# A change to a kernel

A Trainium2 kernel in Tile for eight cores. Each change is traced through the code before it is run; then its result is given, and at the end why.

## The inputs

From the reference program:

~~~python
kernel_name = 'mk_seq_postln_d1_jaxref_r4_c38f5d'
~~~

The reference program's inputs, by name, type and shape, before any split over the cores:

~~~text
L0_attn_q: bfloat16 [8, 1024, 256]
L0_attn_in_proj_weight: bfloat16 [768, 256]
L0_attn_in_proj_bias: bfloat16 [768]
L0_attn_out_w: bfloat16 [256, 256]
L0_attn_out_b: bfloat16 [256]
L0_attn_rel_pe: bfloat16 [129, 16]
L0_ffn_w1: bfloat16 [1024, 256]
L0_ffn_b1: bfloat16 [1024]
L0_ffn_w2: bfloat16 [256, 1024]
L0_ffn_b2: bfloat16 [256]
~~~

## The kernel

This version passes the check below. Lines that stand in the diff are not repeated here, as marked.

~~~python
from concourse import bass, mybir
BF = mybir.dt.bfloat16
F32 = mybir.dt.float32
# ... lines 4 to 12 stand in the diff
    nc = tc.nc
    out = outs[0]
    x_d = ins["L0_attn_q"]
    from contextlib import ExitStack
# ... lines 17 to 55 stand in the diff
                                fill=1.0, base=0, channel_multiplier=1)
        hm = cst.tile([128, 8], F32, name="hm")
        nc.gpsimd.memset(hm[:], 1.0)
        nc.gpsimd.affine_select(out=hm[:], in_=hm[:], pattern=[[-16, 8]], compare_op=ALU.is_ge,
# ... lines 60 to 65 stand in the diff
            nc.gpsimd.affine_select(out=rs[:], in_=rs[:], pattern=[[-16, 2], [0, 8], [-1, 16]],
                                    compare_op=ALU.not_equal, fill=1.0, base=-32 * rg, channel_multiplier=1)
        m8 = cst.tile([128, 32, 8], BF, name="m8")
        nc.gpsimd.memset(m8[:], 1.0)
        nc.gpsimd.affine_select(out=m8[:], in_=m8[:], pattern=[[0, 32], [-16, 8]], compare_op=ALU.is_ge,
                                fill=0.0, base=0, channel_multiplier=1)
        nc.gpsimd.affine_select(out=m8[:], in_=m8[:], pattern=[[0, 32], [16, 8]], compare_op=ALU.is_ge,
                                fill=0.0, base=15, channel_multiplier=-1)
        seld = cst.tile([128, 4, 32], BF, name="seld")
# ... lines 75 to 198 stand in the diff
        al1 = cst.tile([128, 8], F32, name="al1")
        al2 = cst.tile([128, 2], F32, name="al2")
# ... lines 201 to 327 stand in the diff
            for t in range(2):
                nc.vector.bn_stats(out=st[:, t, :], in_=src[:, t, :])
            for t in range(2):
                nc.vector.bn_aggr(out=mv[:, t, :], in_=st[:, t, :])
            ve = wrk.tile([128, 2], F32, tag="ve", name="ve")
            rstd = wrk.tile([128, 2], F32, tag="rstd", name="rstd")
            nc.gpsimd.tensor_scalar(out=ve[:], in0=mv[:, :, 1], scalar1=EPS, scalar2=None, op0=ALU.add)
            nc.gpsimd.tensor_tensor(out=rstd[:], in0=ve[:], in1=halfc[:], op=ALU.pow)
# ... lines 336 to 392 stand in the diff
~~~

## The check

Each version is built for the chip and then run in the instruction-level simulator with its race detector on. The run must end, and the outputs must be finite and agree with the reference within bounds. A version can fail by a data race, a semaphore race, a deadlock, NaN or inf, wrong values, a read of memory that it has not written, or a refusal by the build. The simulator fills memory that was never written with NaN and refuses most reads of bytes that still belong to an earlier tile. Tile gives a tile its slot at its first write; tiles of one tag take their slots in the order in which the code first writes them, while other ready work may be reordered; a deadlock over slots is found when the kernel is built. The race detector takes semaphore waits and drains, with what follows from them, as order. Queue order serves between TensorE's matmuls and transposes, except in the row-tile case below; on another engine it does not order a compute instruction's write after an earlier compute instruction's read, whatever the distance. It also counts as data races, when nothing orders them, two engines on one PSUM bank and 32-partition quadrant, reads included; two matmuls from different row tiles of one tiling mode into one bank and quadrant; and two Pool instructions in which different Q7 cores both read or both write the same 16 partitions, the cores being counted from each operand's start partition. A wait on an engine's compute instruction covers its earlier compute instructions. Most reads of SBUF or PSUM bytes last written under another tensor's name are refused, padding included.

## Change 1, to the kernel above

~~~diff
--- before.py
+++ after.py
@@ -4,9 +4,11 @@
 ACT = mybir.ActivationFunctionType
 ALU = mybir.AluOpType
 AX = mybir.AxisListType
+ET = mybir.EngineType
 NCH = 4
 EPS = 1e-5
 SHIFT = 32.0
+LAG = 3
 def input_shard_spec():
     return {"L0_attn_q": (("core_a", "core_b", "hbm"), None, None)}
 def kernel(tc, ins, outs):
@@ -17,39 +19,42 @@
     with ExitStack() as ctx:
         cst = ctx.enter_context(tc.tile_pool(name="cst", bufs=1))
         wrk = ctx.enter_context(tc.tile_pool(name="wrk", bufs=2))
-        ppool = ctx.enter_context(tc.tile_pool(name="pp", bufs=5))
+        ppool = ctx.enter_context(tc.tile_pool(name="pp", bufs=6))
         ps = ctx.enter_context(tc.tile_pool(name="ps", bufs=3, space=bass.MemoryType.PSUM))
         pso = ctx.enter_context(tc.tile_pool(name="pso", bufs=1, space=bass.MemoryType.PSUM))
+        ctx.enter_context(tc.manual_schedule(engines={ET.PE, ET.Activation, ET.DVE, ET.Pool, ET.SP}))
+        def S(dt=F32, shape=(128, 2, 512)):
+            return ps.tile(list(shape), dt, tag="S", name="S")
+        def MI(dt=F32, shape=(128, 512)):
+            return pso.tile(list(shape), dt, tag="MI", name="MI")
         xn_t = cst.tile([128, 8, 256], BF, name="xn_t")
         xr = x_d[:, :, :].rearrange("o (t p) e -> p (o t) e", p=128)
         win = cst.tile([128, 6, 256], BF, name="win")
         wr = ins["L0_attn_in_proj_weight"][:, :].rearrange("(t p) e -> p t e", p=128)
+        bin_d = ins["L0_attn_in_proj_bias"]
+        pe_d = ins["L0_attn_rel_pe"]
+        binq = cst.tile([128, 6], BF, name="binq")
+        pe2 = cst.tile([2, 8, 16], BF, name="pe2")
+        pe_n = cst.tile([128, 16], BF, name="pe_n")
+        bv = cst.tile([128, 256], BF, name="bv")
+        wo_n = cst.tile([128, 2, 256], BF, name="wo_n")
+        w1_n = cst.tile([128, 8, 256], BF, name="w1_n")
+        w2_n = cst.tile([128, 2, 1024], BF, name="w2_n")
+        b1 = cst.tile([128, 8], BF, name="b1")
+        b2 = cst.tile([128, 256], BF, name="b2")
+        wo_p = cst.tile([128, 2, 16, 32], BF, name="wo_p")
+        nc.scalar.dma_start(out=win[:, 0:3:2, :], in_=wr[:, 0:3:2, :])
         nc.sync.dma_start(out=xn_t[:, 0:4, :], in_=xr[:, 0:4, :])
-        nc.scalar.dma_start(out=win[:], in_=wr)
         nc.sync.dma_start(out=xn_t[:, 4:8, :], in_=xr[:, 4:8, :])
-        binq = cst.tile([128, 6], BF, name="binq")
-        bin_d = ins["L0_attn_in_proj_bias"]
         nc.scalar.dma_start(out=binq[:], in_=bin_d[:].rearrange("(t p) -> p t", p=128), allow_slow_non_contiguous=True)
-        pe_d = ins["L0_attn_rel_pe"]
-        edge = cst.tile([128, 2], BF, name="edge")
-        for i, r in enumerate((0, 128)):
-            for h in range(8):
-                nc.gpsimd.dma_start(out=edge[16 * h:16 * h + 16, i:i + 1],
-                                    in_=pe_d[r:r + 1, :].rearrange("o d -> d o"), allow_slow_non_contiguous=True)
-        pe_n = cst.tile([128, 16], BF, name="pe_n")
-        nc.scalar.dma_start(out=pe_n[:], in_=pe_d[0:128, :])
-        bv = cst.tile([128, 256], BF, name="bv")
-        nc.scalar.dma_start(out=bv[:], in_=bin_d[512:768].partition_broadcast(128))
-        wo_n = cst.tile([128, 2, 256], BF, name="wo_n")
-        nc.sync.dma_start(out=wo_n[:], in_=ins["L0_attn_out_w"][:, :].rearrange("(t p) e -> p t e", p=128))
-        w1_n = cst.tile([128, 8, 256], BF, name="w1_n")
-        nc.sync.dma_start(out=w1_n[:], in_=ins["L0_ffn_w1"][:, :].rearrange("(t p) e -> p t e", p=128))
-        w2_n = cst.tile([128, 2, 1024], BF, name="w2_n")
-        nc.sync.dma_start(out=w2_n[:], in_=ins["L0_ffn_w2"][:, :].rearrange("(t p) e -> p t e", p=128))
-        b1 = cst.tile([128, 8], BF, name="b1")
-        nc.sync.dma_start(out=b1[:], in_=ins["L0_ffn_b1"][:].rearrange("(t p) -> p t", p=128), allow_slow_non_contiguous=True)
-        b2 = cst.tile([128, 256], BF, name="b2")
-        nc.sync.dma_start(out=b2[:], in_=ins["L0_ffn_b2"][:].partition_broadcast(128))
+        for i in range(2):
+            nc.scalar.dma_start(out=pe2[i:i + 1, :, :], in_=pe_d[128 * i:128 * i + 1, :].unsqueeze(1).to_broadcast([1, 8, 16]))
+        nc.sync.dma_start(out=pe_n[:], in_=pe_d[0:128, :])
+        nc.sync.dma_start(out=win[:, 4:6, :], in_=wr[:, 4:6, :])
+        nc.sync.dma_start(out=bv[:], in_=bin_d[512:768].partition_broadcast(128))
+        nc.sync.dma_start(out=win[:, 1:4:2, :], in_=wr[:, 1:4:2, :])
+        zt = cst.tile([128, 512], BF, name="zt")
+        nc.vector.memset(zt[:], 0.0)
         ident = cst.tile([128, 128], BF, name="ident")
         nc.gpsimd.memset(ident[:], 0.0)
         nc.gpsimd.affine_select(out=ident[:], in_=ident[:], pattern=[[-1, 128]], compare_op=ALU.not_equal,
@@ -60,6 +65,9 @@
                                 fill=0.0, base=0, channel_multiplier=1)
         nc.gpsimd.affine_select(out=hm[:], in_=hm[:], pattern=[[16, 8]], compare_op=ALU.is_ge,
                                 fill=0.0, base=15, channel_multiplier=-1)
+        vaug = cst.tile([128, 8, 16, 32], BF, name="vaug")
+        nc.vector.memset(vaug[:], 0.0)
+        nc.vector.memset(vaug[:, :, :, 16:17], 1.0)
         rs = cst.tile([128, 2, 8, 16], BF, name="rs")
         nc.gpsimd.memset(rs[:], 0.0)
         for rg in range(4):
@@ -75,124 +83,86 @@
         nc.gpsimd.memset(seld[:], 0.0)
         nc.gpsimd.affine_select(out=seld[:], in_=seld[:], pattern=[[-32, 4], [0, 32]], compare_op=ALU.not_equal,
                                 fill=1.0, base=-16, channel_multiplier=1)
-        vaug = cst.tile([128, 8, 16, 32], BF, name="vaug")
-        nc.gpsimd.memset(vaug[:], 0.0)
-        nc.gpsimd.memset(vaug[:, :, :, 16:17], 1.0)
-        def S(dt=F32, shape=(128, 2, 512)):
-            return ps.tile(list(shape), dt, tag="S", name="S")
-        def MI(dt=F32, shape=(128, 512)):
-            return pso.tile(list(shape), dt, tag="MI", name="MI")
-        def after(a, b):
-            tc.add_manual_dep(a.ins, b.ins.name, mybir.DependencyInfo(mybir.DependencyClass.NoSync, mybir.DependencyReason.DATA),
-                              reason="psum accumulation flags")
-        def chain(mms):
-            for a, b in zip(mms[1:], mms[:-1]):
-                after(a, b)
+        halfc = cst.tile([128, 2], F32, name="halfc")
+        nc.gpsimd.memset(halfc[:], -0.5)
+        nc.gpsimd.memset(wo_p[:], 0.0)
+        nc.sync.dma_start(out=wo_n[:], in_=ins["L0_attn_out_w"][:, :].rearrange("(t p) e -> p t e", p=128))
+        nc.gpsimd.tensor_copy(out=wo_p[:, :, :, 0:16], in_=wo_n[:].rearrange("p t (h d) -> p t h d", d=16))
+        warm = MI()
+        for _ in range(8):
+            nc.tensor.matmul(warm[:], lhsT=zt[:, 0:128], rhs=zt[:], start=True, stop=True)
         winT = cst.tile([128, 2, 768], BF, name="winT")
+        winT4 = winT[:].rearrange("p k (t j) -> p k t j", j=128)
         xT = cst.tile([128, 2, 1024], BF, name="xT")
-        def tr_win(ts):
-            t_ = S(BF, (128, 2048))
-            for n, t in enumerate(ts):
-                for k in range(2):
-                    nc.tensor.transpose(t_[:, (k * len(ts) + n) * 128:(k * len(ts) + n + 1) * 128],
-                                        win[:, t, k * 128:(k + 1) * 128], ident[:])
+        qT = [cst.tile([128, 1024], BF, name=f"qT{h}") for h in range(2)]
+        kT = [[cst.tile([128, 1024], BF, name=f"kT{h}_{v}") for v in range(3)] for h in range(2)]
+        wt = cst.tile([128, 376], BF, name="wt")
+        pepad = cst.tile([16, 392], BF, name="pepad")
+        kb = cst.tile([128, 2, 3], F32, name="kb")
+        qbs, qbds, onorm = {}, {}, {}
+        def tr_win(ts, t_, ev):
             for k in range(2):
                 for n, t in enumerate(ts):
-                    o = (k * len(ts) + n) * 128
-                    nc.scalar.copy(out=winT[:, k, t * 128:(t + 1) * 128], in_=t_[:, o:o + 128])
+                    o = (k * 2 + n) * 128
+                    nc.tensor.transpose(t_[:, o:o + 128], win[:, t, k * 128:(k + 1) * 128], ident[:])
+            d = ts[1] - ts[0]
+            ev(out=winT4[:, :, ts[0]:ts[1] + 1:d, :], in_=t_[:, 0:512].rearrange("p (k n j) -> p k n j", k=2, n=2))
         def tr_x(th):
             t_ = S(BF, (128, 2048))
             for k in range(2):
                 for n in range(4):
                     o = (k * 4 + n) * 128
                     nc.tensor.transpose(t_[:, o:o + 128], xn_t[:, th * 4 + n, k * 128:(k + 1) * 128], ident[:])
+                ev = (nc.vector.tensor_copy, nc.scalar.copy)[k]
+                ev(out=xT[:, k, th * 512:(th + 1) * 512], in_=t_[:, k * 512:(k + 1) * 512])
+        def proj(t, n, dst):
             for k in range(2):
-                nc.vector.tensor_copy(out=xT[:, k, th * 512:(th + 1) * 512], in_=t_[:, k * 512:(k + 1) * 512])
-        tr_win((0, 2))
+                nc.tensor.matmul(dst, lhsT=winT[:, k, t * 128:(t + 1) * 128],
+                                 rhs=xT[:, k, n * 512:(n + 1) * 512], start=(k == 0), stop=(k == 1))
+        def q_evac(h, n, src):
+            nc.vector.tensor_scalar(out=qT[h][:, n * 512:(n + 1) * 512], in0=src,
+                                    scalar1=binq[:, h:h + 1], scalar2=0.25, op0=ALU.add, op1=ALU.mult)
+        def mkqbd(c, h):
+            q_ = wrk.tile([128, 8, 256], BF, tag="qbd", name="qbd", bufs=3)
+            qbds[(c, h)] = q_
+            for g in range(8):
+                nc.vector.tensor_scalar(out=q_[:, g, :], in0=qT[h][:, c * 256:(c + 1) * 256], scalar1=hm[:, g:g + 1],
+                                        scalar2=None, op0=ALU.mult)
+        def mkqb(c, h, rg):
+            if rg == 0:
+                qbs[(c, h)] = wrk.tile([128, 8, 256], BF, tag="qb", name="qb", bufs=3)
+            p_ = MI()
+            for pp in range(2):
+                nc.tensor.matmul(p_[:, pp * 256:(pp + 1) * 256],
+                                 lhsT=rs[32 * rg:32 * rg + 32, pp, :, :].rearrange("p a b -> p (a b)"),
+                                 rhs=qT[h][32 * rg:32 * rg + 32, c * 256:(c + 1) * 256], start=True, stop=True)
+            m8b = m8[:].rearrange("p a b -> p (a b)").unsqueeze(1).to_broadcast([128, 2, 256])
+            nc.vector.tensor_tensor(out=qbs[(c, h)][:, 2 * rg:2 * rg + 2, :], in0=p_[:].rearrange("p (a i) -> p a i", a=2),
+                                    in1=m8b, op=ALU.mult)
+        t_ = S(BF, (128, 2048))
+        tr_win((0, 2), t_, nc.scalar.copy)
         tr_x(0)
         tr_x(1)
-        qT = [cst.tile([128, 1024], BF, name=f"qT{h}") for h in range(2)]
-        kT = [[cst.tile([128, 1024], BF, name=f"kT{h}_{v}") for v in range(3)] for h in range(2)]
-        qbd = [cst.tile([128, 8, 1024], BF, name=f"qbd{h}") for h in range(2)]
-        qbs = {}
-        kb = cst.tile([128, 2, 3], F32, name="kb")
+        e_ = MI()
+        nc.tensor.matmul(e_[:, 0:2], lhsT=pe2[:].rearrange("p h d -> p (h d)"), rhs=ident[0:2, 0:2], start=True, stop=True)
+        edge = cst.tile([128, 2], F32, name="edge")
+        nc.vector.tensor_copy(out=edge[:], in_=e_[:, 0:2])
         for h in range(2):
             nc.vector.tensor_copy(out=kb[:, h, 0:1], in_=binq[:, 2 + h:3 + h])
             for v in range(2):
                 nc.vector.tensor_tensor(out=kb[:, h, 1 + v:2 + v], in0=binq[:, 2 + h:3 + h], in1=edge[:, v:v + 1], op=ALU.add)
-        def proj(t, dst):
-            p_ = S()
-            for n in range(2):
-                for k in range(2):
-                    nc.tensor.matmul(p_[:, n, :], lhsT=winT[:, k, t * 128:(t + 1) * 128],
-                                     rhs=xT[:, k, n * 512:(n + 1) * 512], start=(k == 0), stop=(k == 1))
-            return p_
-        def projq(h):
-            p_ = proj(h, None)
-            nc.vector.tensor_scalar(out=qT[h][:], in0=p_[:].rearrange("p a b -> p (a b)"),
-                                    scalar1=binq[:, h:h + 1], scalar2=0.25, op0=ALU.add, op1=ALU.mult)
-        def projk(h):
-            p_ = proj(2 + h, None)
-            for v in (0, 1, 2):
-                e = nc.scalar if v == 0 else nc.vector
-                if v == 0:
-                    nc.scalar.activation(out=kT[h][v][:], in_=p_[:].rearrange("p a b -> p (a b)"),
-                                         func=ACT.Identity, bias=kb[:, h, v:v + 1], scale=1.0)
-                else:
-                    nc.vector.tensor_scalar(out=kT[h][v][:], in0=p_[:].rearrange("p a b -> p (a b)"),
-                                            scalar1=kb[:, h, v:v + 1], scalar2=None, op0=ALU.add)
-        def mkqbd(h):
-            for g in range(8):
-                nc.vector.tensor_scalar(out=qbd[h][:, g, :], in0=qT[h][:], scalar1=hm[:, g:g + 1], scalar2=None, op0=ALU.mult)
-        def mkqb(c, h):
-            qb = wrk.tile([128, 8, 256], BF, tag="qb", name="qb", bufs=3)
-            qbs[(c, h)] = qb
-            m8b = m8[:].rearrange("p a b -> p (a b)").unsqueeze(1).to_broadcast([128, 2, 256])
-            for t in range(2):
-                p_ = S()
-                for b in range(2):
-                    rg = 2 * t + b
-                    for pp in range(2):
-                        nc.tensor.matmul(p_[:, b, pp * 256:(pp + 1) * 256],
-                                         lhsT=rs[32 * rg:32 * rg + 32, pp, :, :].rearrange("p a b -> p (a b)"),
-                                         rhs=qT[h][32 * rg:32 * rg + 32, c * 256:(c + 1) * 256], start=True, stop=True)
-                for b in range(2):
-                    hh = 2 * (2 * t + b)
-                    nc.vector.tensor_tensor(out=qb[:, hh:hh + 2, :], in0=p_[:, b, :].rearrange("p (a i) -> p a i", a=2),
-                                            in1=m8b, op=ALU.mult)
-        projq(0)
-        projk(0)
-        mkqbd(0)
-        def mkv():
-            for tp in range(4):
-                p_ = S()
-                for b in range(2):
-                    for k in range(2):
-                        nc.tensor.matmul(p_[:, b, 0:256], lhsT=xT[:, k, (2 * tp + b) * 128:(2 * tp + b + 1) * 128],
-                                         rhs=winT[:, k, 512:768], start=(k == 0), stop=(k == 1))
-                for b in range(2):
-                    nc.vector.tensor_tensor(out=vaug[:, 2 * tp + b, :, 0:16],
-                                            in0=p_[:, b, 0:256].rearrange("p (h d) -> p h d", d=16),
-                                            in1=bv[:].rearrange("p (h d) -> p h d", d=16), op=ALU.add)
-        pepad = cst.tile([16, 392], BF, name="pepad")
-        wt = cst.tile([128, 376], BF, name="wt")
-        def mkwt():
-            t_ = MI(BF, (128, 1024))
-            nc.tensor.transpose(t_[0:16, 0:128], pe_n[:], ident[:])
-            nc.vector.tensor_copy(out=pepad[:, 128:256], in_=t_[0:16, 0:128])
-            nc.vector.tensor_copy(out=pepad[:, 0:128], in_=edge[0:16, 0:1].to_broadcast([16, 128]))
-            nc.vector.tensor_copy(out=pepad[:, 256:392], in_=edge[0:16, 1:2].to_broadcast([16, 136]))
-            for r in range(8):
-                nc.sync.dma_start(out=wt[16 * r:16 * r + 16, :], in_=pepad[:, 8 - r:8 - r + 376])
-        mkwt()
-        tr_win((4, 5))
-        mkv()
-        mkqb(0, 0)
-        tr_win((1, 3))
-        projq(1)
-        projk(1)
-        mkqbd(1)
-        mkqb(0, 1)
+        q_ = MI()
+        proj(0, 0, q_[:])
+        q_evac(0, 0, q_[:])
+        k_ = S()
+        for n in range(2):
+            proj(2, n, k_[:, n, :])
+        mkqbd(0, 0)
+        nc.scalar.activation(out=kT[0][2][:, 512:1024], in_=k_[:, 1, :], func=ACT.Identity, bias=kb[:, 0, 2:3], scale=1.0)
+        nc.scalar.activation(out=kT[0][2][:, 0:512], in_=k_[:, 0, :], func=ACT.Identity, bias=kb[:, 0, 2:3], scale=1.0)
+        t_ = S(BF, (128, 2048))
+        tr_win((4, 5), t_, nc.vector.tensor_copy)
+        nc.scalar.activation(out=kT[0][0][:], in_=k_[:].rearrange("p a b -> p (a b)"), func=ACT.Identity, bias=kb[:, 0, 0:1], scale=1.0)
         woT = cst.tile([128, 4, 256], BF, name="woT")
         w1T = cst.tile([128, 2, 1024], BF, name="w1T")
         w2T = cst.tile([128, 8, 256], BF, name="w2T")
@@ -201,127 +171,160 @@
         b1f = cst.tile([128, 8], F32, name="b1f")
         sg1 = cst.tile([128, 8, 256], BF, name="sg1")
         sg2 = cst.tile([128, 2, 1024], BF, name="sg2")
-        wo_p = cst.tile([128, 2, 16, 32], BF, name="wo_p")
-        def mkweights():
+        def mkv(tp):
+            p_ = MI()
+            for b in range(2):
+                for k in range(2):
+                    nc.tensor.matmul(p_[:, b * 256:(b + 1) * 256], lhsT=xT[:, k, (2 * tp + b) * 128:(2 * tp + b + 1) * 128],
+                                     rhs=winT[:, k, 512:768], start=(k == 0), stop=(k == 1))
+            for b in range(2):
+                nc.vector.tensor_tensor(out=vaug[:, 2 * tp + b, :, 0:16],
+                                        in0=p_[:, b * 256:(b + 1) * 256].rearrange("p (h d) -> p h d", d=16),
+                                        in1=bv[:].rearrange("p (h d) -> p h d", d=16), op=ALU.add)
+        def mkwt():
+            t_ = MI(BF, (128, 1024))
+            nc.tensor.transpose(t_[0:16, 0:128], pe_n[:], ident[:])
+            nc.vector.tensor_copy(out=pepad[:, 128:256], in_=t_[0:16, 0:128])
+            nc.vector.tensor_copy(out=pepad[:, 0:128], in_=edge[0:16, 0:1].to_broadcast([16, 128]))
+            nc.vector.tensor_copy(out=pepad[:, 256:392], in_=edge[0:16, 1:2].to_broadcast([16, 136]))
+            for r in range(8):
+                nc.sync.dma_start(out=wt[16 * r:16 * r + 16, :], in_=pepad[:, 8 - r:8 - r + 376])
+            late_loads()
+        def late_loads():
+            nc.sync.dma_start(out=wo_p[:, :, 0, 16:17], in_=ins["L0_attn_out_b"][:].rearrange("(t p o) -> p t o", p=128, o=1),
+                              allow_slow_non_contiguous=True)
+            nc.sync.dma_start(out=w1_n[:], in_=ins["L0_ffn_w1"][:, :].rearrange("(t p) e -> p t e", p=128))
+            nc.sync.dma_start(out=w2_n[:], in_=ins["L0_ffn_w2"][:, :].rearrange("(t p) e -> p t e", p=128))
+            nc.sync.dma_start(out=b1[:], in_=ins["L0_ffn_b1"][:].rearrange("(t p) -> p t", p=128), allow_slow_non_contiguous=True)
+            nc.sync.dma_start(out=b2[:], in_=ins["L0_ffn_b2"][:].partition_broadcast(128))
+        def mktrw(ts):
+            t_ = MI(BF, (128, 1024))
+            tr_win(ts, t_, nc.vector.tensor_copy)
+        def mkq(h, n):
+            q_ = MI()
+            proj(h, n, q_[:])
+            q_evac(h, n, q_[:])
+        def mkk1(n):
+            k_ = MI()
+            proj(3, n, k_[:])
+            sl = slice(n * 512, (n + 1) * 512)
+            nc.vector.tensor_scalar(out=kT[1][0][:, sl], in0=k_[:], scalar1=kb[:, 1, 0:1], scalar2=None, op0=ALU.add)
+            for v in (2, 1):
+                nc.vector.tensor_scalar(out=kT[1][v][:, sl], in0=kT[1][0][:, sl], scalar1=edge[:, v - 1:v], scalar2=None, op0=ALU.add)
+        def mkk0lo():
+            nc.vector.tensor_scalar(out=kT[0][1][:], in0=kT[0][0][:], scalar1=edge[:, 0:1], scalar2=None, op0=ALU.add)
+        def sign_of(dst, src):
+            f = "p a b -> p (a b)"
+            nc.vector.tensor_scalar(out=dst[:].rearrange(f), in0=src[:].rearrange(f), scalar1=3e38, scalar2=1.0, op0=ALU.mult, op1=ALU.min)
+            nc.vector.tensor_scalar(out=dst[:].rearrange(f), in0=dst[:].rearrange(f), scalar1=-1.0, scalar2=None, op0=ALU.max)
+        def prep_al1():
             nc.vector.tensor_reduce(out=al1[:], in_=w1_n[:], axis=AX.X, op=ALU.add, apply_absolute_value=True)
             nc.vector.tensor_scalar(out=al1[:], in0=al1[:], scalar1=1.0 / 256, scalar2=None, op0=ALU.mult)
+            nc.vector.tensor_copy(out=b1f[:], in_=b1[:])
+        def prep_al2():
             nc.vector.tensor_reduce(out=al2[:], in_=w2_n[:], axis=AX.X, op=ALU.add, apply_absolute_value=True)
             nc.vector.tensor_scalar(out=al2[:], in0=al2[:], scalar1=1.0 / 1024, scalar2=None, op0=ALU.mult)
-            nc.vector.tensor_copy(out=b1f[:], in_=b1[:])
-            nc.scalar.activation(out=sg1[:].rearrange("p a b -> p (a b)"), in_=w1_n[:].rearrange("p a b -> p (a b)"), func=ACT.Sign)
-            nc.scalar.activation(out=sg2[:].rearrange("p a b -> p (a b)"), in_=w2_n[:].rearrange("p a b -> p (a b)"), func=ACT.Sign)
+        def scale_sg2():
             for t in range(2):
                 nc.vector.tensor_scalar(out=sg2[:, t, :], in0=sg2[:, t, :], scalar1=al2[:, t:t + 1], scalar2=None, op0=ALU.mult)
-            nc.gpsimd.memset(wo_p[:], 0.0)
-            nc.gpsimd.tensor_copy(out=wo_p[:, :, :, 0:16], in_=wo_n[:].rearrange("p t (h d) -> p t h d", d=16))
-            nc.sync.dma_start(out=wo_p[:, :, 0, 16:17], in_=ins["L0_attn_out_b"][:].rearrange("(t p o) -> p t o", p=128, o=1),
-                              allow_slow_non_contiguous=True)
+        def mkwoT():
             t_ = MI(BF, (128, 1024))
             for q in range(4):
                 for t in range(2):
                     nc.tensor.transpose(t_[:, (q * 2 + t) * 128:(q * 2 + t + 1) * 128],
                                         wo_p[:, t, 4 * q:4 * q + 4, :].rearrange("p a b -> p (a b)"), ident[:])
             nc.vector.tensor_copy(out=woT[:].rearrange("p q e -> p (q e)"), in_=t_[:])
-            for k in range(2):
-                t_ = MI(BF, (128, 1024))
-                for m in range(8):
-                    nc.tensor.transpose(t_[:, m * 128:(m + 1) * 128], sg1[:, m, k * 128:(k + 1) * 128], ident[:])
-                nc.vector.tensor_copy(out=w1T[:, k, :], in_=t_[:])
-            for mh in range(2):
-                t_ = MI(BF, (128, 1024))
-                for m in range(4):
-                    for t in range(2):
-                        nc.tensor.transpose(t_[:, (m * 2 + t) * 128:(m * 2 + t + 1) * 128],
-                                            sg2[:, t, (mh * 4 + m) * 128:(mh * 4 + m + 1) * 128], ident[:])
-                nc.vector.tensor_copy(out=w2T[:, mh * 4:mh * 4 + 4, :].rearrange("p m d -> p (m d)"), in_=t_[:])
-        def sc_far(c, hf, jb, v, w0, w):
-            i0 = c * 256 + w0
-            for t in range(2):
+        def mkw1T(k):
+            t_ = MI(BF, (128, 1024))
+            for m in range(8):
+                nc.tensor.transpose(t_[:, m * 128:(m + 1) * 128], sg1[:, m, k * 128:(k + 1) * 128], ident[:])
+            nc.vector.tensor_copy(out=w1T[:, k, :], in_=t_[:])
+        def mkw2T(mh):
+            t_ = MI(BF, (128, 1024))
+            for m in range(4):
+                for t in range(2):
+                    nc.tensor.transpose(t_[:, (m * 2 + t) * 128:(m * 2 + t + 1) * 128],
+                                        sg2[:, t, (mh * 4 + m) * 128:(mh * 4 + m + 1) * 128], ident[:])
+            nc.vector.tensor_copy(out=w2T[:, mh * 4:mh * 4 + 4, :].rearrange("p m d -> p (m d)"), in_=t_[:])
+        def far_units(c, hf, jb, v, w0, w):
+            def mk(t):
+                def score():
+                    s_ = S()
+                    for b in range(2):
+                        rg = 2 * t + b
+                        nc.tensor.matmul(s_[:, b, 0:2 * w], lhsT=kT[hf][v][32 * rg:32 * rg + 32, jb * 128:(jb + 1) * 128],
+                                         rhs=qbds[(c, hf)][32 * rg:32 * rg + 32, 2 * rg:2 * rg + 2, w0:w0 + w], start=True, stop=True)
+                    p_ = ppool.tile([128, 2, 512], BF, tag="P", name="P")
+                    nc.scalar.activation(out=p_[:, :, 0:2 * w], in_=s_[:, :, 0:2 * w], func=ACT.Exp, bias=-SHIFT)
+                    segs = [(2 * (2 * t + b) + pp, p_[:, b, pp * w:(pp + 1) * w]) for b in range(2) for pp in range(2)]
+                    return [(jb, w0, w, segs)]
+                return score
+            return [mk(0), mk(1)]
+        def near_unit(c, hf, subs):
+            def score():
                 s_ = S()
-                for b in range(2):
-                    rg = 2 * t + b
-                    nc.tensor.matmul(s_[:, b, 0:2 * w], lhsT=kT[hf][v][32 * rg:32 * rg + 32, jb * 128:(jb + 1) * 128],
-                                     rhs=qbd[hf][32 * rg:32 * rg + 32, 2 * rg:2 * rg + 2, i0:i0 + w], start=True, stop=True)
+                n = len(subs)
+                for b, (jb, s, v) in enumerate(subs):
+                    nc.tensor.matmul(s_[:, b, :], lhsT=kT[hf][v][:, jb * 128:(jb + 1) * 128],
+                                     rhs=qbds[(c, hf)][:, :, s * 64:s * 64 + 64], start=True, stop=(v != 0))
+                    if v == 0:
+                        sv = s_[:, b, :].rearrange("p (h i) -> p h i", i=64)
+                        for g in range(8):
+                            o = jb * 128 - (c * 256 + s * 64 + 8 * g) + 184
+                            nc.tensor.matmul(sv[:, :, 8 * g:8 * g + 8], lhsT=wt[:, o:o + 128],
+                                             rhs=qbs[(c, hf)][:, :, s * 64 + 8 * g:s * 64 + 8 * g + 8], start=False, stop=(g == 7))
                 p_ = ppool.tile([128, 2, 512], BF, tag="P", name="P")
-                nc.scalar.activation(out=p_[:, :, 0:2 * w], in_=s_[:, :, 0:2 * w], func=ACT.Exp, bias=-SHIFT)
-                segs = []
-                for b in range(2):
-                    for pp in range(2):
-                        segs.append((2 * (2 * t + b) + pp, p_[:, b, pp * w:(pp + 1) * w]))
-                yield jb, w0, w, segs
-        def sc_near(c, hf, subs):
-            s_ = S()
-            n = len(subs)
-            for b, (jb, s, v) in enumerate(subs):
-                i0 = c * 256 + s * 64
-                nc.tensor.matmul(s_[:, b, :], lhsT=kT[hf][v][:, jb * 128:(jb + 1) * 128],
-                                 rhs=qbd[hf][:, :, i0:i0 + 64], start=True, stop=(v != 0))
-                if v == 0:
-                    sv = s_[:, b, :].rearrange("p (h i) -> p h i", i=64)
-                    for g in range(8):
-                        o = jb * 128 - (i0 + 8 * g) + 184
-                        nc.tensor.matmul(sv[:, :, 8 * g:8 * g + 8], lhsT=wt[:, o:o + 128],
-                                         rhs=qbs[(c, hf)][:, :, s * 64 + 8 * g:s * 64 + 8 * g + 8], start=False, stop=(g == 7))
-            p_ = ppool.tile([128, 2, 512], BF, tag="P", name="P")
-            nc.scalar.activation(out=p_[:, 0:n, :], in_=s_[:, 0:n, :], func=ACT.Exp, bias=-SHIFT)
-            for b, (jb, s, v) in enumerate(subs):
-                yield jb, s * 64, 64, [(h, p_[:, b, h * 64:(h + 1) * 64]) for h in range(8)]
-        def plan(c):
-            near, items = [], []
-            for jb in range(8):
+                nc.scalar.activation(out=p_[:, 0:n, :], in_=s_[:, 0:n, :], func=ACT.Exp, bias=-SHIFT)
+                return [(jb, s * 64, 64, [(h, p_[:, b, h * 64:(h + 1) * 64]) for h in range(8)]) for b, (jb, s, v) in enumerate(subs)]
+            return score
+        def plan(c, hf):
+            near, far = [], []
+            for jb in range(7, -1, -1):
                 if jb == 2 * c - 1:
                     near.append((jb, 0, 0))
-                    items.append(("F", jb, 1, 64, 192))
+                    far += far_units(c, hf, jb, 1, 64, 192)
                 elif jb == 2 * c:
                     near += [(jb, 0, 0), (jb, 1, 0), (jb, 2, 0), (jb, 3, 1)]
                 elif jb == 2 * c + 1:
                     near += [(jb, 0, 2), (jb, 1, 0), (jb, 2, 0), (jb, 3, 0)]
                 elif jb == 2 * c + 2:
                     near.append((jb, 3, 0))
-                    items.append(("F", jb, 2, 0, 192))
+                    far += far_units(c, hf, jb, 2, 0, 192)
                 else:
-                    items.append(("F", jb, 1 if jb < 2 * c else 2, 0, 256))
-            ns = [("N", near[i:i + 2]) for i in range(0, len(near), 2)]
+                    far += far_units(c, hf, jb, 1 if jb < 2 * c else 2, 0, 256)
+            ns = [near_unit(c, hf, near[i:i + 2]) for i in range(0, len(near), 2)]
+            if c == 0:
+                return far[:10] + [u for p in zip(far[10:], ns) for u in p] + ns[len(far) - 10:]
             res = []
-            while items or ns:
-                if items:
-                    res.append(items.pop(0))
-                if ns:
-                    res.append(ns.pop(0))
+            while far or ns:
+                res += far[:2] + ns[:1]
+                far, ns = far[2:], ns[1:]
             return res
-        onorm = {}
-        def attention(c, hf):
-            o_ = pso.tile([128, 2, 256], F32, tag="O", name="O")
-            started = {}
-            pl = plan(c)
-            total = sum(1 for it in pl for _ in range(2 if it[0] == "F" else len(it[1])))
-            cnt = 0
-            for it in pl:
-                gen = sc_far(c, hf, *it[1:]) if it[0] == "F" else sc_near(c, hf, it[1])
-                for jb, w0, w, segs in gen:
-                    cnt += 1
-                    for h, ap in segs:
-                        cg, qd = h % 4, h // 4
-                        mm = nc.tensor.matmul(o_[32 * cg:32 * cg + 32, qd, w0:w0 + w], lhsT=vaug[:, jb, hf * 8 + h, :], rhs=ap,
-                                              start=cg not in started, stop=False, skip_group_check=True)
-                        if cg in started:
-                            after(mm, started[cg])
-                        else:
-                            started[cg] = mm
-            osb = wrk.tile([128, 512], BF, tag="osb", name="osb")
-            nc.vector.tensor_copy(out=osb[:], in_=o_[:].rearrange("p a b -> p (a b)"))
+        class Acc:
+            pass
+        def av(acc, entry):
+            for jb, w0, w, segs in entry:
+                if acc.o is None:
+                    acc.o = pso.tile([128, 2, 256], F32, tag="O", name="O")
+                for h, ap in segs:
+                    cg, qd = h % 4, h // 4
+                    nc.tensor.matmul(acc.o[32 * cg:32 * cg + 32, qd, w0:w0 + w], lhsT=vaug[:, jb, acc.hf * 8 + h, :], rhs=ap,
+                                     start=cg not in acc.started, stop=False, skip_group_check=True)
+                    acc.started.add(cg)
+        def osb_copy(acc):
+            acc.osb = wrk.tile([128, 512], BF, tag="osb", name="osb")
+            nc.vector.tensor_copy(out=acc.osb[:], in_=acc.o[:].rearrange("p a b -> p (a b)"))
+        def normalise(acc):
             d_ = MI()
-            nc.tensor.matmul(d_[:], lhsT=seld[:].rearrange("p a b -> p (a b)"), rhs=osb[:], start=True, stop=True)
+            nc.tensor.matmul(d_[:], lhsT=seld[:].rearrange("p a b -> p (a b)"), rhs=acc.osb[:], start=True, stop=True)
             rec = wrk.tile([128, 512], F32, tag="rec", name="rec")
             nc.vector.reciprocal(out=rec[:], in_=d_[:])
-            on = wrk.tile([128, 2, 256], BF, tag=f"on{hf}", name=f"on{hf}")
-            nc.vector.tensor_tensor(out=on[:].rearrange("p a b -> p (a b)"), in0=osb[:], in1=rec[:], op=ALU.mult)
-            onorm[(c, hf)] = on
+            on = wrk.tile([128, 2, 256], BF, tag=f"on{acc.hf}", name=f"on{acc.hf}")
+            nc.vector.tensor_tensor(out=on[:].rearrange("p a b -> p (a b)"), in0=acc.osb[:], in1=rec[:], op=ALU.mult)
+            onorm[(acc.c, acc.hf)] = on
         hpre = [cst.tile([128, 8, 256], BF, name=f"hpre{c}") for c in range(NCH)]
-        hact = hpre
         xb = [cst.tile([128, 2, 256], F32, name=f"xb{c}") for c in range(NCH)]
-        halfc = cst.tile([128, 2], F32, name="halfc")
-        nc.gpsimd.memset(halfc[:], -0.5)
+        fin = [cst.tile([128, 2, 256], BF, name=f"fin{c}") for c in range(NCH)]
         def layernorm(src, dst):
             st = wrk.tile([128, 2, 6], F32, tag="st", name="st")
             mv = wrk.tile([128, 2, 2], F32, tag="mv", name="mv")
@@ -336,57 +339,148 @@
             for t in range(2):
                 nc.vector.tensor_scalar(out=dst[:, t, :], in0=src[:, t, :], scalar1=mv[:, t, 0:1], scalar2=rstd[:, t:t + 1],
                                         op0=ALU.subtract, op1=ALU.mult)
-        def post(c, last):
+        xns, xnTs = {}, {}
+        def post_y(c):
             y_ = MI()
             yv = y_[:].rearrange("p (t e) -> p t e", t=2)
-            chain([nc.tensor.matmul(yv[:, t, :], lhsT=onorm[(c, q // 2)][:, q % 2, t * 128:(t + 1) * 128], rhs=woT[:, q, :],
-                                    start=(q == 0), stop=(q == 3)) for t in range(2) for q in range(4)])
+            for t in range(2):
+                for q in range(4):
+                    nc.tensor.matmul(yv[:, t, :], lhsT=onorm[(c, q // 2)][:, q % 2, t * 128:(t + 1) * 128], rhs=woT[:, q, :],
+                                     start=(q == 0), stop=(q == 3))
             r_ = wrk.tile([128, 2, 256], F32, tag="r", name="r")
             nc.vector.tensor_tensor(out=r_[:], in0=yv, in1=xn_t[:, 2 * c:2 * c + 2, :], op=ALU.add)
             xn = wrk.tile([128, 2, 256], BF, tag="xn", name="xn")
             layernorm(r_, xn)
             for t in range(2):
                 nc.gpsimd.tensor_tensor(out=xb[c][:, t, :], in0=xn[:, t, :], in1=b2[:], op=ALU.add)
+            xns[c] = xn
+        def post_t(c):
             t_ = MI(BF, (128, 1024))
             for k in range(2):
                 for t in range(2):
                     o = (k * 2 + t) * 128
-                    nc.tensor.transpose(t_[:, o:o + 128], xn[:, t, k * 128:(k + 1) * 128], ident[:])
+                    nc.tensor.transpose(t_[:, o:o + 128], xns[c][:, t, k * 128:(k + 1) * 128], ident[:])
             xnT = wrk.tile([128, 2, 256], BF, tag="xnT", name="xnT")
             nc.vector.tensor_copy(out=xnT[:].rearrange("p a b -> p (a b)"), in_=t_[:, 0:512])
-            for mp in range(4):
-                f_ = S(F32, (128, 512)) if last else MI()
-                chain([nc.tensor.matmul(f_[:, u * 256:(u + 1) * 256], lhsT=w1T[:, k, (2 * mp + u) * 128:(2 * mp + u + 1) * 128],
-                                        rhs=xnT[:, k, :], start=(k == 0), stop=(k == 1)) for u in range(2) for k in range(2)])
-                for u in range(2):
-                    m = 2 * mp + u
-                    nc.vector.tensor_scalar(out=hpre[c][:, m, :], in0=f_[:, u * 256:(u + 1) * 256], scalar1=al1[:, m:m + 1],
-                                            scalar2=b1f[:, m:m + 1], op0=ALU.mult, op1=ALU.add)
-        for c in range(NCH):
-            for hf in range(2):
-                attention(c, hf)
-                if c + 1 < NCH:
-                    mkqb(c + 1, hf)
-                if c == 0 and hf == 0:
-                    mkweights()
-            post(c, c == NCH - 1)
-        fin = [cst.tile([128, 2, 256], BF, name=f"fin{c}") for c in range(NCH)]
-        every = [cst.tile([128, 8, 512], BF, name=f"every{c}") for c in range(NCH)]
-        with tc.collective(replica_groups=[list(range(8))], shared_outs=[e[:] for e in every], sems=NCH) as cc:
-            for c in range(NCH):
-                nc.scalar.activation(out=hact[c][:].rearrange("p a b -> p (a b)"), in_=hpre[c][:].rearrange("p a b -> p (a b)"),
-                                     func=ACT.Gelu)
-                y_ = S(F32, (128, 2, 256))
-                chain([nc.tensor.matmul(y_[:, t, :], lhsT=hact[c][:, m, t * 128:(t + 1) * 128], rhs=w2T[:, m, :],
-                                        start=(m == 0), stop=(m == 7)) for t in range(2) for m in range(8)])
-                r_ = wrk.tile([128, 2, 256], F32, tag="r", name="r")
-                nc.vector.tensor_tensor(out=r_[:], in0=y_[:], in1=xb[c][:], op=ALU.add)
-                layernorm(r_, fin[c])
-                cc.remote_dma_broadcast_einops(every[c][:], fin[c][:].rearrange("p a b -> p (a b)"), remote_sem=cc.sems[c], repeat="R p f -> S p R f")
-            for c in range(NCH):
-                cc.wait_inc(cc.sems[c], 16, acquire=[every[c][:]])
-                for t in range(2):
-                    eng = nc.sync if t == 0 else nc.scalar
-                    tok = c * 256 + t * 128
-                    eng.dma_start(out=out[:, tok:tok + 128, :].rearrange("r p e -> p r e"),
+            xnTs[c] = xnT
+        def ffn1(c, m, dst):
+            for k in range(2):
+                nc.tensor.matmul(dst, lhsT=w1T[:, k, m * 128:(m + 1) * 128], rhs=xnTs[c][:, k, :], start=(k == 0), stop=(k == 1))
+        def post_f(c, mp):
+            f_ = MI()
+            for u in range(2):
+                ffn1(c, 2 * mp + u, f_[:, u * 256:(u + 1) * 256])
+            for u in range(2):
+                m = 2 * mp + u
+                nc.vector.tensor_scalar(out=hpre[c][:, m, :], in0=f_[:, u * 256:(u + 1) * 256], scalar1=al1[:, m:m + 1],
+                                        scalar2=b1f[:, m:m + 1], op0=ALU.mult, op1=ALU.add)
+        def gelu(c):
+            nc.scalar.activation(out=hpre[c][:].rearrange("p a b -> p (a b)"), in_=hpre[c][:].rearrange("p a b -> p (a b)"), func=ACT.Gelu)
+        ysave = {}
+        def ffn2(c, t):
+            if t == 0:
+                ysave[c] = MI()
+            yv = ysave[c][:].rearrange("p (t e) -> p t e", t=2)
+            for m in range(8):
+                nc.tensor.matmul(yv[:, t, :], lhsT=hpre[c][:, m, t * 128:(t + 1) * 128], rhs=w2T[:, m, :], start=(m == 0), stop=(m == 7))
+        def ln2(c):
+            yv = ysave[c][:].rearrange("p (t e) -> p t e", t=2)
+            r_ = wrk.tile([128, 2, 256], F32, tag="r", name="r")
+            nc.vector.tensor_tensor(out=r_[:], in0=yv, in1=xb[c][:], op=ALU.add)
+            layernorm(r_, fin[c])
+        every = [cst.tile([128, 8, 512], BF, name=f"every{c % 2}_{c}") if c < 2 else None for c in range(NCH)]
+        every[2], every[3] = (cst.tile([128, 8, 512], BF, name=f"every{c}") for c in (2, 3))
+        cc = ctx.enter_context(tc.collective(replica_groups=[list(range(8))], shared_outs=[e[:] for e in every], sems=NCH))
+        def send(c):
+            cc.remote_dma_broadcast_einops(every[c][:], fin[c][:].rearrange("p a b -> p (a b)"), remote_sem=cc.sems[c], repeat="R p f -> S p R f")
+        def store(c):
+            cc.wait_inc(cc.sems[c], 16, acquire=[every[c][:]])
+            for t in range(2):
+                tok = c * 256 + t * 128
+                nc.sync.dma_start(out=out[:, tok:tok + 128, :].rearrange("r p e -> p r e"),
                                   in_=every[c][:].rearrange("p r (t e) -> p r t e", t=2)[:, :, t, :])
+        blocks = [(c, hf) for c in range(NCH) for hf in range(2)]
+        tasks = {}
+        def at(b, s, *fs):
+            tasks.setdefault((b, s), []).extend(fs)
+        def L(f, *a):
+            return lambda: f(*a)
+        at(0, 0, L(mkv, 3)); at(0, 1, mkwt); at(0, 2, L(mktrw, (1, 3)), mkk0lo); at(0, 3, L(mkv, 2))
+        at(0, 4, L(mkqb, 0, 0, 0)); at(0, 5, L(mkk1, 0)); at(0, 6, L(mkv, 1)); at(0, 7, L(mkqb, 0, 0, 1))
+        at(0, 8, L(mkqb, 0, 0, 2)); at(0, 9, L(mkqb, 0, 0, 3)); at(0, 10, L(mkv, 0)); at(0, 11, L(mkk1, 1))
+        at(0, 12, L(mkq, 1, 0), L(mkqbd, 0, 1)); at(0, 13, L(mkq, 0, 1)); at(0, 14, L(mkq, 1, 1))
+        for rg, s in enumerate((3, 5, 6, 7)):
+            at(1, s, L(mkqb, 0, 1, rg))
+        at(1, 8, mkwoT); at(1, 9, prep_al1); at(1, 11, L(sign_of, sg1, w1_n))
+        for rg, s in enumerate((12, 13, 14, 15)):
+            at(1, s, L(mkqb, 1, 0, rg))
+        at(1, 10, L(mkqbd, 1, 0))
+        at(2, 7, L(mkw1T, 0)); at(2, 8, L(mkw1T, 1))
+        at(3, 11, prep_al2); at(3, 13, L(sign_of, sg2, w2_n)); at(3, 15, scale_sg2)
+        at(4, 2, L(mkw2T, 0)); at(4, 3, L(mkw2T, 1))
+        for b, (c, hf) in enumerate(blocks):
+            if 2 <= b and b + 1 < len(blocks):
+                c2, h2 = blocks[b + 1]
+                sl = (3, 5, 9, 11) if hf == 0 else (5, 6, 7, 8)
+                if b == 4:
+                    sl = (5, 7, 9, 11)
+                for rg, s in enumerate(sl):
+                    at(b, s, L(mkqb, c2, h2, rg))
+                at(b, 9, L(mkqbd, c2, h2))
+            if hf == 0 and c > 0:
+                at(b, 6, L(post_y, c - 1)); at(b, 10, L(post_t, c - 1))
+                for mp in range(4):
+                    at(b, 12 + mp, L(post_f, c - 1, mp))
+        at(5, 1, L(gelu, 0), L(gelu, 1))
+        at(5, 9, L(ffn2, 0, 0)); at(5, 10, L(ffn2, 0, 1), L(ln2, 0), L(send, 0))
+        at(5, 12, L(ffn2, 1, 0)); at(5, 13, L(ffn2, 1, 1), L(ln2, 1), L(send, 1))
+        at(7, 5, L(store, 0)); at(7, 9, L(store, 1))
+        stream = []
+        for b, (c, hf) in enumerate(blocks):
+            acc = Acc()
+            acc.c, acc.hf, acc.o, acc.started = c, hf, None, set()
+            us = plan(c, hf)
+            for j, u in enumerate(us):
+                stream.append((b, j, u, acc, j == len(us) - 1))
+            assert len(us) == 17, len(us)
+        pend = []
+        ready = []
+        for b, j, u, acc, last in stream:
+            entry = u()
+            for f in ready:
+                f()
+            ready = []
+            if (b, j) in tasks and not (b > 0 and False):
+                for f in tasks.pop((b, j)):
+                    f()
+            if b > 0 and j == 4:
+                normalise(prev)
+            pend.append((entry, acc, last))
+            if len(pend) > LAG:
+                e, a, l = pend.pop(0)
+                av(a, e)
+                if l:
+                    osb_copy(a)
+                    prev = a
+        assert not tasks, tasks
+        for e, a, l in pend:
+            av(a, e)
+        gelu(2)
+        osb_copy(a)
+        normalise(a)
+        post_y(3)
+        ffn2(2, 0)
+        ffn2(2, 1)
+        post_t(3)
+        f2 = [S(F32, (128, 4, 256)) for _ in range(2)]
+        for m in range(8):
+            ffn1(3, m, f2[m // 4][:, m % 4, :])
+            nc.scalar.activation(out=hpre[3][:, m, :], in_=f2[m // 4][:, m % 4, :], func=ACT.Gelu, bias=b1f[:, m:m + 1], scale=al1[:, m:m + 1])
+        ln2(2)
+        send(2)
+        ffn2(3, 0)
+        ffn2(3, 1)
+        ln2(3)
+        send(3)
+        store(2)
+        store(3)
~~~

### Trace

1. The diff, in its order.
- Header: `ET`, `LAG = 3`.
- Pools: `pp` goes to 6 buffers. `ps` (tag S, 3 buffers) and `pso` (tags MI and O, 1 buffer) stay. `manual_schedule` is entered for PE, Activation, DVE, Pool and SP.
- Loads: `win` in three parts, `pe2` replaces the `edge` DMAs, the FFN loads move to `late_loads`.
- Constants: `zt`, `vaug` memset on DVE, `halfc`, `wo_p`, eight warm matmuls into MI.
- Prologue: projections, `kT`, `qT`, with `qbd` now per chunk in `wrk` (3 buffers).
- Weights: split into tasks, with Sign replaced by mult/min/max.
- Attention: units plus `av` lagging by three units. `after` and `chain` are gone.
- Post: split into `post_y`, `post_t`, `post_f`, `gelu`, `ffn2`, `ln2`, `send`, `store`, with a hand-written tail.

2. PSUM space. An S tile is [128, 2, 512] fp32, 4 KiB per partition, so two banks. Three of them take six banks, MI takes one and O takes one. The Trainium skill's PSUM page gives eight banks of 2 KiB. All eight are used and the sum fits. The tail's `f2` tile (4 x 256 fp32) is also 4 KiB.

3. Warm-up. `warm = MI()` is written by eight matmuls from `zt[:, 0:128]` and `zt`, memset on DVE before. Nobody reads it, so its slot frees after the last matmul. `e_ = MI()` follows: `pe2` on two partitions against `ident[0:2, 0:2]` yields both edge rows as columns, and `edge` is fp32 and copied out. Each of the two rows of `pe2` is filled by its own DMA. This closes.

4. Is every operand of block 0 written before it is read? `plan(0, 0)` has far blocks 7 to 3 (10 units), jb 2 (2 units) and nine near pieces in 5 units: 17, which meets the assert.
- Far units read `kT[0][2]`, written in the prologue.
- `av` of unit 0 comes at j = 3 and needs `vaug` 7, from `mkv(3)` at step 0. Unit 4 (jb 5) comes at j = 7, after `mkv(2)` at 3. Unit 8 (jb 3) comes at 11, after `mkv(1)` at 6. The near units with jb 1 and 0 come after `mkv(0)` at 10.
- The first near unit is j = 11. `qbs[(0, 0)]` is complete at step 9, `wt` at step 1, and `kT[0][1]` at step 2.
The order holds.

5. Block 1 reads `kT[1]` and `qbds[(0, 1)]`. `mkk1(0)` and `mkk1(1)` run at steps 5 and 11 after `mktrw((1, 3))` at 2, and `mkq(1, 0)` precedes `mkqbd(0, 1)` at 12. `qbs[(0, 1)]` is filled at steps 3 to 7 of block 1. For c = 0 its near units again begin at 11. Closed.

6. Does the O slot recycle? The last entry of a block (unit 16) is popped when `pend` exceeds 3, at j = 2 of the next block, and `osb_copy(a)` follows at once. The next block's first `av` comes at j = 3, and `normalise(prev)` at j = 4. With one O buffer the DVE read stands before the new first write in program order. P tiles: at most four pending, six slots. Closed.

7. Accumulation flags without `after`. `start=cg not in acc.started` sets the flag on the first matmul of each quadrant of the O bank. TensorE matmuls complete in program order, as the Trainium skill's TensorE page states, and PE is in the manual set. The first matmul clears the bits of its bank and quadrant, and later columns find clear bits and overwrite. Closed.

8. Does any MI tile stay alive across another `MI()`? Most helpers write and evacuate in one call. The exception is `ysave[c] = MI()` in `ffn2(c, 0)`, read only by `ln2(c)`.
- c = 0: `ffn2(0, 0)` at (5, 9), `ffn2(0, 1)` and `ln2(0)` at (5, 10). The (5, 9) list also holds `mkqbd`, which takes no PSUM; the `mkqb` steps are 5 to 8. No MI lies between.
- c = 1: (5, 12) then (5, 13). Block 5 has hf = 1, so no `post_f` falls there. No MI between.
- c = 2 and 3 are in the tail.

9. The tail, line by line. `normalise(a)` uses MI and its reciprocal reads it. `post_y(3)` uses MI and its add reads it. Then `ffn2(2, 0)`: `ysave[c] = MI()` takes the only MI slot, and `ffn2(2, 1)` writes its second half. Then `post_t(3)`: `t_ = MI(BF, (128, 1024))`, same tag, one buffer. The only reader of `ysave[2]` is `nc.vector.tensor_tensor(out=r_[:], in0=yv, in1=xb[c][:], op=ALU.add)` in `ln2(2)`, which is written after `post_t(3)` and after the whole `f2` loop.

10. Can that reader run ahead? Its inputs are ready: `ysave[2]` is complete and `xb[2]` was filled in block 6. In a free schedule it could be moved ahead. However, DVE is named in `tc.manual_schedule(engines={ET.PE, ET.Activation, ET.DVE, ET.Pool, ET.SP})`, so DVE keeps the written order. On DVE that order is: layernorm of `post_y(3)`, then `nc.vector.tensor_copy(out=xnT[:]..., in_=t_[:, 0:512])`, then the add of `ln2(2)`.

11. The cycle. The first transpose into `t_` on PE waits for the MI slot, hence for the add of `ln2(2)`. That add stands behind the `xnT` copy on DVE. The copy waits for the transposes into `t_`. Three links close a ring: transpose, copy, add, transpose. No second MI buffer exists: `pso` has `bufs=1`. The `S` slots do not help, since `post_t` calls `MI`.

12. Remaining tail. `f2` takes two S tiles, free once the exponentials have read theirs. `ffn2(3, 0)` takes MI after `ln2(2)` and would be fine on its own. `gelu(2)` reads `hpre[2]`, filled in block 6. The Sign replacement, min(3e38·x, 1) then max with -1, gives ±1 for weights of usual size. `store` waits on `cc.sems[c]` for 16, one semaphore per chunk. Nothing here comes earlier than the ring.

13. Weighing. The blocks before the tail close in slots, coverage and flags. The ring over the single MI slot is certain once DVE follows the written order, and it is met when slots are given out at build, before any run. The remaining doubt is whether the manual order leaves that one add free to move. The forecast is a deadlock.

Verdict before the run: it deadlocks (chance of passing: 7 in 100).

### Result

The version deadlocked.

~~~text
concourse.bass_interp.DeadlockException: Deadlock detected!
Tile MI_3145 (needed by I-3146, InstMatmult from kernel.py::362) is waiting for a slot of tag 'MI' (without tag= or offset=, a tile's tag is its name) of pool 'pso' (bufs=1); all of that tag's slots are held by MI_3128.
If the tiles on a line above must be live at the same time, raise bufs= for their tag or give some of them another tag.
Core 0, ins I-3147, InstMatmult from kernel.py::362 deadlocked waiting for instruction I-3146, InstMatmult from kernel.py::362 to start in instruction I-3147
Core 0, ins I-3148, InstMatmult from kernel.py::362 deadlocked waiting for instruction I-3147, InstMatmult from kernel.py::362 to start in instruction I-3148
Core 0, ins I-3151, InstTensorCopy from kernel.py::364 deadlocked waiting for instruction I-3147, InstMatmult from kernel.py::362 to complete in instruction I-3151
Core 0, ins I-3151, InstTensorCopy from kernel.py::364 deadlocked waiting for instruction I-3149, InstMatmult from kernel.py::362 to complete in instruction I-3151
Core 0, ins I-3151, InstTensorCopy from kernel.py::364 deadlocked waiting for instruction I-3148, InstMatmult 
~~~

## Trying a fix

Steps 9 to 11 found this fault: `MI_3128` is `ysave[2]` and `MI_3145` is the `t_` of `post_t(3)`, whose first transpose is I-3146. I-3151 is the `xnT` copy, ahead of the `ln2(2)` add on DVE. The message is cut after that copy.

~~~diff
--- before.py
+++ after.py
@@ -472,4 +472,5 @@
         ffn2(2, 0)
         ffn2(2, 1)
+        ln2(2)
         post_t(3)
         f2 = [S(F32, (128, 4, 256)) for _ in range(2)]
@@ -477,5 +478,4 @@
             ffn1(3, m, f2[m // 4][:, m % 4, :])
             nc.scalar.activation(out=hpre[3][:, m, :], in_=f2[m // 4][:, m % 4, :], func=ACT.Gelu, bias=b1f[:, m:m + 1], scale=al1[:, m:m + 1])
-        ln2(2)
         send(2)
         ffn2(3, 0)
~~~

The add that frees `ysave[2]` now stands before the `xnT` copy on DVE, and it needs only finished matmuls and `xb[2]`. The first transpose of `post_t(3)` can then take the single MI slot. No tile is added: PSUM stays at eight banks, and tag `r` holds two tiles in two slots. `send(2)` keeps its place. The remaining risk is a race or a wrong value that the build failure hid in the large rewrite. Chance of passing: 77 in 100.

The patched version passed the check.

The run confirms that moving `ln2(2)` before `post_t(3)` breaks the ring, and that no second fault hid behind it for this check; the patched version was not run on a chip. The patch cures the fault. It gives up the written order in which the `xnT` copy came before all of `ln2(2)`: the layernorm now precedes that copy too. Moving `post_t(3)` ahead of `ffn2(2, 0)` is another, untested place.

## Why change 1 failed

A tile gets its slot at its first write, and `pso` gives tag `MI` one slot, so a second `MI` tile must wait for the last reader of the first. That reader must not stand, in an order the engine keeps, behind work that needs the second tile.

Before the change, `post` wrote and read each `MI` tile in turn. The second FFN's output took `y_ = S(F32, (128, 2, 256))` for every chunk, so it held no `MI` slot.

On a chip. The build stops while the instructions are being ordered, so no program exists and nothing reaches a chip.

The trace in hindsight. Steps 9 to 11 decided it, and they hold. Recounted, the unit totals (12 far and 5 near for chunk 0), the pop at j = 2, the `mkv` steps and the eight banks agree with the code.

Step 10 rested on a reading of `manual_schedule`, whose definition is not printed. Step 13 kept as its doubt whether the add could move ahead; the first result settles that it did not. The patched version passed with only the place of `ln2(2)` changed, so no fault in the lines of steps 3 to 8 and 12 shows in the simulator check. Step 12 named no second fault.

To carry over. When a helper is split so that a tile is written in one call and read in a later one, list every allocation of its tag between the two calls and compare the tiles alive with the tag's buffers; with one buffer, a single allocation between them must wait for that later read. Under a manual engine order, also check whether the only reader stands behind an instruction that needs the next tile.
